# A change to a kernel

A Trainium2 kernel in raw Bass. Each change is traced through the code before it is run; then its result is given, and at the end why.

## The inputs

From the reference program:

~~~python
kernel_name = 'mk_vit_tower_d1_tok_img768_r4_3ce28e'
~~~

The reference program's inputs, by name, type and shape:

~~~text
x: float32 [64, 3, 64, 64]
L0_tok_gamma: float32 [3840]
L0_tok_beta: float32 [3840]
L0_tok_W: float32 [3840, 192]
L0_tok_b: float32 [192]
L0_attn_W_qkv: float32 [192, 576]
L0_attn_b_qkv: float32 [576]
L0_attn_W_proj: float32 [192, 192]
L0_attn_b_proj: float32 [192]
L0_attn_W_gp: float32 [192, 49]
L0_attn_alpha: float32 []
L0_ffn_v_w: float32 [192]
L0_ffn_v_b: float32 []
L0_ffn_gate_w: float32 [192, 8]
L0_ffn_gate_b: float32 [8]
L0_ffn_w1: float32 [8, 192, 768]
L0_ffn_b1: float32 [8, 768]
L0_ffn_w2: float32 [8, 768, 192]
L0_ffn_b2: float32 [8, 192]
L0_ffn_out_w: float32 [2, 192]
L0_ffn_out_b: float32 [192]
L0_ffn_bk_scale: float32 [192]
~~~

## The kernel

This version passes the check below. Parts that the changes do not touch are left out, as marked.

~~~python
from contextlib import ExitStack
import concourse.bass as bass
from concourse import mybir
F32 = mybir.dt.float32
BF16 = mybir.dt.bfloat16
I32 = mybir.dt.int32
U32 = mybir.dt.uint32
ACT = mybir.ActivationFunctionType
ALU = mybir.AluOpType
AX = mybir.AxisListType
P = 128
IMAGES, PLACES, D = 64, 16, 192
TOKENS = IMAGES * PLACES
TILES = TOKENS // P
HALF = TILES // 2
RING = 4
SPLIT = 2
HT = HALF * P
LO = 128
HI = D - LO
SHIFTS = 5
FEATURES = 3840
CHUNKS = 8
INNER = 6
EDGE = 96
CROWS = [P] * INNER + [EDGE] * 2
GROUPS = 49
VG = D + GROUPS
E, F = 8, 768
FC = F // P
FH = F // 2
TOP = 2
BLOCKS = (TOP * TOKENS - E) // P + E
BCOLS = BLOCKS + 1
FAR = 2 * TOP * TOKENS
EPS = 1e-5
SCALE = float(D) ** -0.5
C_ID, C_DIAG, C_TRI, C_ONE = 0, 128, 256, 384
C_MULT = 512
C_EXP = C_MULT + CHUNKS
C_THR = C_EXP + E
C_RESET = C_THR + E
C_BLK = C_RESET + E * TILES
C_BLK128 = C_BLK + BCOLS
C_TILE = C_BLK128 + BCOLS
C_PART = C_TILE + TOP * TILES
C_OFF = C_PART + 1
C_ALL = C_OFF + P
def tower(nc, pixels, mult_w, edge_w, gammas_betas, tok_b, wqkv, wpg, b_proj, alpha, gate, w1, w2, b2, spec_w, bk,
          consts, out):
    hn2_rows = nc.dram_tensor("hn2_rows", (TOKENS, D), F32, kind="Internal").ap()
    y_rows = nc.dram_tensor("y_rows", (TOP * TOKENS, D), F32, kind="Internal").ap()
    with ExitStack() as ctx:
        def sb(name, shape, dt=F32):
            return ctx.enter_context(nc.sbuf_tensor(name, shape, dt))
        def sem(name):
            return ctx.enter_context(nc.semaphore(name))
        bank = [ctx.enter_context(nc.psum_tensor(f"bank{i}", [P, 512], F32)) for i in range(5, 8)]
        psT = ctx.enter_context(nc.psum_tensor("psT", [P, 4, 512], F32))
        psE = ctx.enter_context(nc.psum_tensor("psE", [P, 512], F32))
        b0, b1, b2k, b3 = (psT[:, i, :] for i in range(4))
        b4 = psE[:, :]
        b5, b6, b7 = (t[:, :] for t in bank)
        cst = sb("cst", [P, C_ALL])
        X = sb("X", [P, CHUNKS, TOKENS])
        sizes = [2 * TOKENS, TOKENS, 2 * D, CHUNKS * (D + 1), SHIFTS * D, SHIFTS * D, TILES * D, D]
        early = sb("early", [P, max(sum(sizes), E * FC * D)])
        starts = [sum(sizes[:i]) for i in range(len(sizes) + 1)]
        part = [early[:, starts[i]:starts[i + 1]] for i in range(len(sizes))]
        Xsq = part[0].rearrange("p (a n) -> p a n", a=2)
# ... lines 71 to 74 left out
        bacc = part[5].rearrange("p (a n) -> p a n", a=SHIFTS)
        ttmp = part[6].rearrange("p (a n) -> p a n", a=TILES)
        colsum = part[7]
        w2s = early[:, 0:E * FC * D].rearrange("p (a n) -> p a n", n=D)
        gb = sb("gb", [P, 2, CHUNKS, SHIFTS])
        gam, bet = gb[:, 0], gb[:, 1]
        tokb = sb("tokb", [P, D])
        g_sb = sb("g_sb", [P, D])
        bw_sb = sb("bw_sb", [P, D])
        st = sb("st", [P, 12, TILES])
        h = sb("h", [P, TILES, D])
        hb = sb("hb", [P, TILES, D])
        hn = sb("hn", [P, TILES, D])
        bn6 = sb("bn6", [P, TILES, 6])
# ... lines 89 to 92 left out
        nmr = sb("nmr", [P, TILES])
        hnTa = sb("hnTa", [P, TOKENS])
        hnTb = sb("hnTb", [HI + 1, TOKENS])
        wqa = sb("wqa", [P, 3 * D])
        wqb = sb("wqb", [HI + 1, 3 * D])
        wpa = sb("wpa", [P, VG])
        wpb = sb("wpb", [HI, VG])
# ... lines 100 to 104 left out
        qk = sb("qk", [P, 4, TOKENS])
        q0, k0, q1, k1 = qk[:, 0], qk[:, 1], qk[0:HI, 2], qk[0:HI, 3]
        hg = qk[:, 0, 0:F]
        hT = qk[:, 1, 0:F].rearrange("p (c n) -> p c n", n=P)
        combT = qk[0:E, 2]
        vp = sb("vp", [P, TILES, D])
        gw = sb("gw", [P, TILES, GROUPS])
        gred = sb("gred", [P, 3, TILES])
        gwT = sb("gwT", [GROUPS, TOKENS])
        maps = sb("maps", [P, 4, TILES, P])
        gwm, tt, Aw, AT = (maps[:, i] for i in range(4))
        Wt = maps[:, :, :, :].rearrange("p a t n -> p (a t n)")[:, 0:RING * SHIFTS * D].rearrange(
            "p (a s n) -> p a s n", a=RING, s=SHIFTS)
# ... lines 118 to 133 left out
        M = sb("M", [P, TILES, E])
# ... lines 135 to 141 left out
        gidr = sb("gidr", [P, BCOLS], I32)
        offb = sb("offb", [P, P], BF16)
        offs = sb("offs", [P, TOP * TILES], BF16)
        ohoff = sb("ohoff", [P, TOP * TILES, P], BF16)
        ohblk = sb("ohblk", [P, TOP * TILES, BCOLS])
        tabr = sb("tabr", [P, TOP * TILES, 2, BCOLS], BF16)
        tab = sb("tab", [P, 5, BCOLS])
        gid = sb("gid", [P, BCOLS], I32)
        sid = sb("sid", [P, BCOLS], I32)
# ... lines 151 to 154 left out
        nblk = sb("nblk", [1, 2], I32)
        comb = sb("comb", [P, TILES, E])
        combt = sb("combt", [P, TOP, TILES, E])
        b2s = sb("b2s", [E, D])
        sw = sb("sw", [3, D])
        bks = sb("bks", [3, D])
        feat = sb("feat", [3, TOKENS])
        v2 = sb("v2", [P, PLACES])
        v2r = sb("v2r", [P, PLACES])
        add = sb("add", [P, PLACES, 2])
# ... lines 165 to 167 left out
        back = sb("back", [IMAGES, PLACES, 2])
        z = sb("z", [IMAGES, 2, PLACES])
        zz = sb("zz", [IMAGES, 4, PLACES])
        w1a = sb("w1a", [P, E, F])
        w1b = X[0:HI + 1, 0:E * F // TOKENS, :].rearrange("p a b -> p (a b)").rearrange("p (e f) -> p e f", e=E)
        xg = sb("xg", [P, D])
        xgTa = sb("xgTa", [P, P])
        xgTb = sb("xgTb", [HI + 1, P])
        ysb = sb("ysb", [P, D])
        yb = maps[:, :, :, :].rearrange("p a t n -> p (a t n)")[:, 0:TOP * TILES * D].rearrange(
            "p (j t d) -> p j t d", j=TOP, t=TILES)
        gate_ps = (b2k, b3)
        o_ps = ((b2k, b3), (b6, b5))
        vg = psT[:, 2:4, :].rearrange("p a (b n) -> p a b n", b=2)
        ident = cst[:, C_ID:C_ID + P]
        diag = cst[:, C_DIAG:C_DIAG + P]
        ones = cst[:, C_ONE:C_ONE + P]
        half = [slice(0, HALF), slice(HALF, TILES)]
        cols = [slice(0, HT), slice(HT, TOKENS)]
        names = """s_cst s_gb s_tokb s_qkv s_wp s_bpr s_alpha s_gate s_b2 s_sw s_w1a s_w1b s_w2 s_bk
            v_weff a_sq v_chain p_chain p_prod p_acc pe_w t_sum t_bias v_bias v_h p_hb pe_hT a_hT pe_qk av_qk a_q v_qk pe_vg a_vp a_gelu
            v_gsub a_gexp v_gw pe_gwT a_gwT pe_wvT a_wvT pe_wg a_wg
            pe_s pe_gw v_csub a_cexp v_A pe_AT a_AT pe_o v_h1 d_hn2 pe_h2T v_hT pe_gate v_v pe_vT a_vT d_v
            v_lsub a_lexp v_M pe_rank v_tabr pe_tab v_tab v_emap p_ones a_sig v_sig v_comb pe_combT v_feat d_feat v_sw
            a_combT d_gather pe_xT a_xgT pe_up0 pe_up1 a_ge pe_hgT v_hgT pe_y v_y d_scatter pe_base v_base
            d_yb0 d_yb1 d_yb2 d_yb3 v_out d_out p_gidx p_sidx p_pass p_col v_sq p_done p_spread v_cmul a_Aw a_hn v_nmr v_offs p_off v_hnb a_off v_var a_sd""".split()
        S = {n: sem(n) for n in dict.fromkeys(names)}
        d_x = [sem(f"d_x{c}") for c in range(CHUNKS)]
        d_w = [sem(f"d_w{c}") for c in range(CHUNKS)]
        block = ctx.enter_context(nc.Block())
        @block.sync
        def _(sp):
            sp.dma_start(cst[:, :], consts).then_inc(S["s_cst"], 16)
            sp.dma_start(gb[:, :, :, :], gammas_betas).then_inc(S["s_gb"], 16)
            for c in range(CHUNKS):
                k = CROWS[c]
                if c < INNER:
                    if c >= RING:
                        sp.wait_ge(S["v_weff"], c - RING + 1)
                        sp.wait_ge(S["p_prod"], c - RING + 1)
                    sp.dma_start(Wt[:, c % RING, :, :], mult_w[c]).then_inc(d_w[c], 16)
                else:
                    sp.dma_start(We[:, c - INNER, :], edge_w[c - INNER]).then_inc(d_w[c], 16)
                sp.dma_start(X[0:k, c, :], pixels[c, 0:k, :]).then_inc(d_x[c], 16)
            sp.dma_start(tokb[:, :], tok_b.partition_broadcast(P)).then_inc(S["s_tokb"], 16)
            sp.dma_start(wqa[:, :], wqkv[0:LO]).then_inc(S["s_qkv"], 16)
            sp.dma_start(wqb[:, :], wqkv[LO:]).then_inc(S["s_qkv"], 16)
            sp.dma_start(wpa[:, :], wpg[0:LO]).then_inc(S["s_wp"], 16)
            sp.dma_start(wpb[:, :], wpg[LO:]).then_inc(S["s_wp"], 16)
            sp.dma_start(bpr[:, :], b_proj.partition_broadcast(P)).then_inc(S["s_bpr"], 16)
            sp.dma_start(sig[:, 0:1], alpha.partition_broadcast(P)).then_inc(S["s_alpha"], 16)
            sp.dma_start(wgate[:, :], gate[0:LO]).then_inc(S["s_gate"], 16)
            sp.dma_start(wgateb[:, :], gate[LO:]).then_inc(S["s_gate"], 16)
            sp.dma_start(b2s[:, :], b2).then_inc(S["s_b2"], 16)
            sp.dma_start(sw[:, :], spec_w).then_inc(S["s_sw"], 16)
            sp.dma_start(bks[:, :], bk.partition_broadcast(3)).then_inc(S["s_bk"], 16)
            sp.dma_start(w1a[:, :, :], w1[:, 0:LO, :].rearrange("e p f -> p e f")).then_inc(S["s_w1a"], 16)
            sp.wait_ge(S["t_sum"], 1)
            sp.dma_start(w1b, w1[:, LO:, :].rearrange("e p f -> p e f")).then_inc(S["s_w1b"], 16)
            sp.wait_ge(S["v_h"], 2)
            sp.wait_ge(S["t_bias"], 1)
            sp.dma_start(w2s[:, :, :], w2.rearrange("e (c p) d -> p (e c) d", p=P)).then_inc(S["s_w2"], 16)
            for f in range(2):
                sp.wait_ge(S["v_hnb"], f + 3)
                sp.wait_ge(S["a_hn"], (f + 3) * (HALF - SPLIT))
                sp.dma_start(hn2_rows[f * HT:(f + 1) * HT].rearrange("(t p) d -> p t d", p=P),
                             hn[:, half[f], :]).then_inc(S["d_hn2"], 16)
            sp.wait_ge(S["a_vT"], 1)
            for d in range(2):
                sp.dma_start(v2[d * IMAGES:(d + 1) * IMAGES, :],
                             vT[:, :].rearrange("t (b n) -> t b n", n=PLACES)).then_inc(S["d_v"], 16)
            sp.wait_ge(S["v_feat"], 1)
            for r in range(2):
                sp.dma_start(feat[r:r + 1, :].rearrange("r (b n) -> r b n", n=PLACES),
                             z[:, r, :]).then_inc(S["d_feat"], 16)
            sp.wait_ge(S["p_done"], 1)
            for q in range(4):
                sp.dma_start(yb[:, 0, 2 * q:2 * q + 2, :],
                             y_rows[2 * q * P:(2 * q + 2) * P].rearrange("(t p) d -> p t d", p=P)
                             ).then_inc(S[f"d_yb{q}"], 16)
                sp.dma_start(yb[:, 1, 2 * q:2 * q + 2, :],
                             y_rows[TOKENS + 2 * q * P:TOKENS + (2 * q + 2) * P].rearrange("(t p) d -> p t d", p=P)
                             ).then_inc(S[f"d_yb{q}"], 16)
            for q in range(4):
                sp.wait_ge(S["v_out"], 2 * q + 2)
                sp.dma_start(out[2 * q * P:(2 * q + 2) * P].rearrange("(t p) d -> p t d", p=P),
                             hb[:, 2 * q:2 * q + 2, :]).then_inc(S["d_out"], 16)
            sp.wait_ge(S["d_out"], 64)
        @block.gpsimd
        def _(pool):
            pool.memset(hnTb[HI:HI + 1, :], 1.0).then_inc(S["p_ones"], 1)
            pool.memset(xgTb[HI:HI + 1, :], 1.0).then_inc(S["p_ones"], 1)
            pool.memset(feat[:, :], 1.0).then_inc(S["p_ones"], 1)
            pool.wait_ge(S["p_ones"], 3)
            pool.wait_ge(S["s_gb"], 16)
            for c in range(CHUNKS):
                pool.wait_ge(d_w[c], 16)
# ... lines 265 to 285 left out
            for i in range(1, SHIFTS):
                pool.wait_ge(S["p_acc"], CHUNKS + i - 1)
                pool.tensor_tensor(bacc[:, 0, :], bacc[:, 0, :], bacc[:, i, :], ALU.add).then_inc(S["p_acc"], 1)
            pool.wait_ge(S["v_weff"], CHUNKS)
            pool.tensor_tensor(colsum, weff[:, 0, 0:D], weff[:, 1, 0:D], ALU.add).then_inc(S["p_col"], 1)
            for c in range(2, CHUNKS):
                pool.wait_ge(S["p_col"], c - 1)
                k = CROWS[c]
                pool.tensor_tensor(colsum[0:k], colsum[0:k], weff[0:k, c, 0:D], ALU.add).then_inc(S["p_col"], 1)
            pool.wait_ge(S["s_bpr"], 16)
            for f in range(2):
                pool.wait_ge(S["v_h"], f + 1)
                pool.tensor_tensor(hb[:, half[f], :], h[:, half[f], :],
                                   bpr[:, :].unsqueeze(1).broadcast_to([P, HALF, D]),
                                   ALU.add).then_inc(S["p_hb"], 1)
            pool.wait_ge(S["v_tab"], 1)
            pool.wait_ge(S["v_emap"], 1)
            pool.wait_ge(S["d_hn2"], 32)
            m = pool.value_load(nblk[0:1, 1:2], min_val=TOP * TOKENS // P - 2, max_val=BLOCKS - 2)
            last_row = pool.to_reg(TOP * TOKENS - 1)
            def gather(b):
                pool.tensor_copy(cur[:, 0:1], gid[:, bass.ds(b, 1)]).then_inc(S["p_gidx"], 1)
                pool.wait_ge(S["p_gidx"], b + 1)
                pool.sem_inc(S["p_pass"], 1)
                pool.indirect_dma_start(xg[:, :], None, hn2_rows,
                                        bass.IndirectOffsetOnAxis(cur[:, 0:1], 0)
                                        ).then_inc(S["d_gather"], 16)
            def scatter(b):
                pool.wait_ge(S["v_y"], b + 1)
                pool.sem_inc(S["p_pass"], 1)
                pool.tensor_copy(cur[:, 1:2], sid[:, bass.ds(b, 1)]).then_inc(S["p_sidx"], 1)
                pool.wait_ge(S["p_sidx"], b + 1)
                pool.sem_inc(S["p_pass"], 1)
                pool.indirect_dma_start(y_rows, bass.IndirectOffsetOnAxis(cur[:, 1:2], 0), ysb[:, :], None,
                                        bounds_check=last_row, oob_is_err=False
                                        ).then_inc(S["d_scatter"], 16)
# ... lines 322 to 327 left out
                pool.sem_inc(S["p_pass"], 1)
# ... lines 329 to 333 left out
            pool.sem_inc(S["p_done"], 1)
        @block.scalar
        def _(act):
# ... lines 337 to 344 left out
            def deviation(f, turn):
                act.wait_ge(S["v_var"], turn)
                act.activation(sd[:, half[f]], var[:, half[f]], ACT.Sqrt).then_inc(S["a_sd"], 1)
            def norm_rows(src, f):
                for t in range(f * HALF + SPLIT, (f + 1) * HALF):
                    act.activation(hn[:, t, :], src[:, t, :], ACT.Identity, bias=nmr[:, t:t + 1],
                                   scale=rstd[:, t:t + 1]).then_inc(S["a_hn"], 1)
# ... lines 352 to 393 left out
            for f in range(2):
                act.wait_ge(S["pe_h2T"], f + 1)
                act.activation(hnTa[:, cols[f]], (b7, b4)[f], ACT.Copy).then_inc(S["a_hT"], 1)
            act.wait_ge(S["v_lsub"], 1)
            act.activation(pr[:, :, :], lg[:, :, :], ACT.Exp).then_inc(S["a_lexp"], 1)
            act.wait_ge(S["pe_vT"], 1)
            act.activation(vT[:, :], b4[0:TILES, 0:P], ACT.Copy).then_inc(S["a_vT"], 1)
            for f in range(2):
                act.wait_ge(S["pe_combT"], f + 1)
                act.activation(combT[:, cols[f]], (b5, b6)[f][0:E, :], ACT.Copy).then_inc(S["a_combT"], 1)
            act.wait_ge(S["v_emap"], 1)
            n = act.value_load(nblk[0:1, 0:1], min_val=TOP * TOKENS // P, max_val=BLOCKS)
            def take_x():
                act.activation(xgTa[:, :], b7[:, 0:P], ACT.Copy).then_inc(S["a_xgT"], 1)
                act.activation(xgTb[0:HI, :], b7[0:HI, P:2 * P], ACT.Copy).then_inc(S["a_xgT"], 1)
            def gelu(part):
                act.activation(hg[:, part * FH:(part + 1) * FH], (b0, b1)[part][:, 0:FH],
                               ACT.Gelu_apprx_tanh).then_inc(S["a_ge"], 1)
            act.wait_ge(S["pe_xT"], 1)
            act.wait_ge(S["p_ones"], 3)
            take_x()
            act.wait_ge(S["pe_up0"], 1)
            gelu(0)
            act.wait_ge(S["pe_up1"], 1)
            gelu(1)
            act.wait_ge(S["pe_xT"], 2)
            take_x()
            with act.Fori(1, n) as i:
                act.wait_ge(S["pe_up0"], i + 1)
                act.wait_ge(S["pe_hgT"], i * 2)
                gelu(0)
                act.wait_ge(S["pe_up1"], i + 1)
                gelu(1)
                act.wait_ge(S["pe_xT"], i + 2)
                take_x()
        @block.vector
        def _(dve):
            count = [0]
            def link(ins):
                count[0] += 1
                ins.then_inc(S["v_chain"], 1)
                dve.wait_ge(S["v_chain"], count[0])
            dve.wait_ge(S["s_cst"], 16)
            dve.tensor_copy(weff[:, :, D:D + 1], cst[:, C_MULT:C_MULT + CHUNKS].unsqueeze(2))
            dve.tensor_copy(offb[:, :], cst[:, C_OFF:C_OFF + P])
            dve.wait_ge(S["s_gb"], 16)
            def sum_squares(c):
                k = CROWS[c]
                dve.wait_ge(S["a_sq"], c + 1)
                mult = cst[0:k, C_MULT + c:C_MULT + c + 1]
                if c == 0:
                    ins = dve.tensor_scalar(sqsum[:, :], Xsq[:, 0, :], mult, None, ALU.mult)
                else:
                    dve.wait_ge(S["v_sq"], c)
                    ins = dve.scalar_tensor_tensor(sqsum[0:k], Xsq[0:k, c % 2, :], mult, sqsum[0:k], ALU.mult, ALU.add)
                ins.then_inc(S["v_sq"], 1)
# ... lines 450 to 476 left out
            dve.tensor_scalar(st[:, 5, :], st[:, 2, :], EPS, None, ALU.add).then_inc(S["v_var"], 1)
# ... lines 478 to 500 left out
                dve.tensor_scalar(var[:, half[f]], mv[:, half[f], 1], EPS, None, ALU.add).then_inc(S["v_var"], 1)
# ... lines 502 to 505 left out
                dve.sem_inc(S["v_nmr"], 1)
# ... lines 507 to 626 left out
            link(dve.tensor_copy(slots[:, 1, :], sloti[:, 1, :]))
            dve.tensor_copy(offs[:, :], slots[:, 1, :])
            link(dve.tensor_tensor(slots[:, 2, :], slots[:, 0, :], slots[:, 1, :], ALU.subtract))
            JT = TOP * TILES
            dve.tensor_tensor(ohoff[:, :, :], offs[:, :].unsqueeze(2).broadcast_to([P, JT, P]),
                              offb[:, :].unsqueeze(1).broadcast_to([P, JT, P]), ALU.is_equal)
            link(dve.tensor_tensor(ohblk[:, :, :], slots[:, 2, :].unsqueeze(2).broadcast_to([P, JT, BCOLS]),
# ... lines 634 to 683 left out
            link(dve.scalar_tensor_tensor(z[:, 1, :], zz[:, 1, :], -1.0, zz[:, 3, :], ALU.mult, ALU.mult))
            link(dve.tensor_scalar(z[:, :, :], z[:, :, :], -10.0, 10.0, ALU.max, ALU.min))
            dve.sem_inc(S["v_feat"], 1)
            n = dve.value_load(nblk[0:1, 0:1], min_val=TOP * TOKENS // P, max_val=BLOCKS)
            def take(b):
                for part in range(2):
                    dve.wait_ge(S["pe_hgT"], b * 2 + part + 1)
                    dve.tensor_copy(hT[:, 3 * part:3 * part + 3, :].rearrange("p c n -> p (c n)"),
                                    (b2k, b3)[part][:, 0:FH]).then_inc(S["v_hgT"], 1)
                dve.wait_ge(S["pe_y"], b + 1)
            take(0)
            dve.tensor_copy(ysb[:, :], b4[:, 0:D]).then_inc(S["v_y"], 1)
            with dve.Fori(1, n) as i:
                take(i)
                dve.wait_ge(S["d_scatter"], i * 16)
                dve.tensor_copy(ysb[:, :], b4[:, 0:D]).then_inc(S["v_y"], 1)
            for t in range(TILES):
                q = t // 2
                if t % 2 == 0:
                    dve.wait_ge(S["pe_base"], q + 1)
                    pb = (b0, b1, b5, b6)[q].rearrange("p (b n) -> p b n", b=2)[:, :, 0:D]
                    dve.tensor_tensor(hb[:, t:t + 2, :], pb, hb[:, t:t + 2, :], ALU.add).then_inc(S["v_base"], 1)
            for t in range(TILES):
                q = t // 2
                dve.wait_ge(S["v_base"], q + 1)
                if t % 2 == 0:
                    dve.wait_ge(S[f"d_yb{q}"], 32)
# ... lines 711 to 715 left out
        def _(pe):
            tview = psT[:, :, :].rearrange("p a (b n) -> p a b n", b=2)
            def tok(t):
                return slice(t * P, (t + 1) * P)
# ... lines 720 to 736 left out
            V = 2 * D
# ... lines 738 to 740 left out
            pe.transpose(b7[0:HI, 256 + LO:256 + D + 1], wqb[:, V + LO:V + D],
                         ident[0:HI + 1, 0:HI + 1]).then_inc(S["pe_wvT"], 1)
            pe.wait_ge(S["a_wvT"], 2)
            pe.wait_ge(S["s_wp"], 32)
            pe.matmul(b7[:, 0:VG], wvTa[:, 0:LO], wpa[:, :], start=True, stop=False)
            pe.matmul(b7[:, 0:VG], wvTb[:, 0:LO], wpb[:, :], start=False, stop=True)
            pe.matmul(b7[0:HI + 1, 256:256 + VG], wvTa[:, LO:D + 1], wpa[:, :], start=True, stop=False,
                      skip_group_check=True)
            pe.matmul(b7[0:HI + 1, 256:256 + VG], wvTb[:, LO:D + 1], wpb[:, :], start=False, stop=True,
                      skip_group_check=True).then_inc(S["pe_wg"], 1)
            pe.wait_ge(S["a_wg"], 2)
            pe.wait_ge(S["p_ones"], 3)
            for f in range(2):
                pe.wait_ge(S["v_hnb"], f + 1)
                pe.wait_ge(S["a_hn"], (f + 1) * (HALF - SPLIT))
                for t in range(HALF):
                    pe.transpose((b7, b4)[f][:, tok(t)], hn[:, f * HALF + t, 0:LO], ident)
# ... lines 758 to 760 left out
            for f in range(2):
# ... lines 762 to 775 left out
                for t in range(HALF):
                    dst = vg[:, t // 2, t % 2, 0:VG]
                    T = f * HALF + t
# ... lines 779 to 781 left out
            for f in range(2):
                pe.wait_ge(S["a_q"], 2 * f + 2)
                pe.wait_ge(S["v_qk"], f + 1)
                for t in range(HALF):
                    T = f * HALF + t
# ... lines 787 to 796 left out
            for f in range(2):
                pe.wait_ge(S["a_gwT"], f + 1)
                for t in range(HALF):
                    T = f * HALF + t
                    mm = pe.matmul((b6, b5)[f][:, tok(t)], gwT[:, tok(T)], gwT[:, tok(T)], start=True, stop=True)
                mm.then_inc(S["pe_gw"], 1)
            for f in range(2):
# ... lines 804 to 809 left out
                for t in range(HALF):
                    T = f * HALF + t
# ... lines 812 to 815 left out
            for f in range(2):
# ... lines 817 to 825 left out
                for t in range(HALF):
                    T = f * HALF + t
# ... lines 828 to 837 left out
            pe.matmul(b3[:, 256:256 + E * TILES], cst[:, C_TRI:C_TRI + P], mo, start=True,
                      stop=True).then_inc(S["pe_rank"], 1)
            pe.wait_ge(S["v_tabr"], 1)
            JT = TOP * TILES
# ... lines 842 to 847 left out
                for t in range(HALF):
                    mm = pe.transpose((b5, b6)[f][0:E, tok(t)], comb[:, f * HALF + t, :], ident)
                mm.then_inc(S["pe_combT"], 1)
            pe.wait_ge(S["s_w1a"], 16)
            pe.wait_ge(S["s_w1b"], 16)
            pe.wait_ge(S["s_w2"], 16)
            pe.wait_ge(S["v_emap"], 1)
            n = pe.value_load(nblk[0:1, 0:1], min_val=TOP * TOKENS // P, max_val=BLOCKS)
            def expert(b):
                return pe.value_load(emap[0:1, bass.ds(b, 1)], min_val=0, max_val=E - 1)
            first = expert(0)
            last_expert = pe.alloc_register("last_expert")
            pe.reg_mov(last_expert, first)
            def turn_x():
                pe.transpose(b7[:, 0:P], xg[:, 0:LO], ident)
                pe.transpose(b7[0:HI, P:2 * P], xg[:, LO:D], ident).then_inc(S["pe_xT"], 1)
            def up(part, e):
                dst = (b0, b1)[part][:, 0:FH]
                fs = slice(part * FH, (part + 1) * FH)
                pe.matmul(dst, xgTa[:, :], w1a[:, bass.ds(e, 1), fs], start=True, stop=False)
                pe.matmul(dst, xgTb[:, :], w1b[:, bass.ds(e, 1), fs], start=False,
                          stop=True).then_inc(S[f"pe_up{part}"], 1)
            def turn_h():
                for c in range(FC):
                    part = c // 3
                    mm = pe.transpose((b2k, b3)[part][:, (c % 3) * P:(c % 3 + 1) * P], hg[:, c * P:(c + 1) * P],
                                      ident)
                    if c % 3 == 2:
                        mm.then_inc(S["pe_hgT"], 1)
            def down(e):
                for c in range(FC):
                    mm = pe.matmul(b4[:, 0:D], hT[:, c, :], w2s[:, bass.ds(e * FC + c, 1), :], start=(c == 0),
                                   stop=(c == FC - 1))
                mm.then_inc(S["pe_y"], 1)
            pe.wait_ge(S["d_gather"], 16)
            pe.wait_ge(S["a_vT"], 1)
            turn_x()
            pe.wait_ge(S["a_xgT"], 2)
            up(0, first)
            up(1, first)
            pe.wait_ge(S["d_gather"], 32)
            turn_x()
            with pe.Fori(1, n) as i:
                e_down = pe.snap(last_expert, min_val=0, max_val=E - 1)
                e_up = expert(i)
                pe.reg_mov(last_expert, e_up)
                pe.wait_ge(S["a_xgT"], i * 2 + 2)
                pe.wait_ge(S["a_ge"], i * 2)
                up(0, e_up)
                pe.wait_ge(S["v_tab"], 1)
                turn_h()
                up(1, e_up)
                pe.wait_ge(S["d_gather"], i * 16 + 32)
                turn_x()
                pe.wait_ge(S["v_hgT"], i * 2)
                down(e_down)
            pe.wait_ge(S["a_ge"], n * 2)
            turn_h()
            pe.wait_ge(S["v_hgT"], n * 2)
            down(pe.snap(last_expert, min_val=0, max_val=E - 1))
            pe.wait_ge(S["a_combT"], 2)
            pe.wait_ge(S["s_b2"], 16)
            pe.wait_ge(S["v_sw"], 1)
            pe.wait_ge(S["d_feat"], 32)
# ... lines 912 to 917 left out
def constants():
    import numpy as np
    c = np.zeros((P, C_ALL), np.float32)
    p = np.arange(P)
    c[:, C_ID:C_ID + P] = np.eye(P)
    c[:, C_DIAG:C_DIAG + P] = p[:, None] // PLACES == p[None, :] // PLACES
    c[:, C_TRI:C_TRI + P] = p[:, None] < p[None, :]
    c[:, C_ONE:C_ONE + P] = 1
    u = np.arange(16)
    side = (u < 15).astype(np.float32) + (u > 0)
    mult = np.broadcast_to((1 + side[:, None] + side[None, :])[:, :, None], (16, 16, 3)).reshape(INNER, P)
    c[:, C_MULT:C_MULT + INNER] = mult.T
    c[:EDGE, C_MULT + INNER:C_MULT + CHUNKS] = 1
    c[:, C_EXP:C_EXP + E] = np.arange(E)
    c[:, C_THR:C_THR + E] = np.arange(E) * P
    c[:, C_RESET:C_RESET + E * TILES] = np.arange(E * TILES) % TILES != 0
    c[:, C_BLK:C_BLK + BCOLS] = np.arange(BCOLS)
    c[:, C_BLK128:C_BLK128 + BCOLS] = np.arange(BCOLS) * P
    c[:, C_TILE:C_TILE + TOP * TILES] = np.arange(TOP * TILES)
    c[:, C_PART] = p + 1
    c[:, C_OFF:C_OFF + P] = p
    return c
def lay_pixels(x):
    import numpy as np
    x = np.asarray(x)
    padded = np.pad(x, ((0, 0), (0, 0), (1, 1), (1, 1)))
    a = np.zeros((CHUNKS, P, TOKENS), x.dtype)
    a[:INNER] = x.reshape(64, 3, 4, 16, 4, 16).transpose(3, 5, 1, 0, 2, 4).reshape(INNER, P, TOKENS)
    inner = padded[:, :, 1:65, 1:65]
    rows = lambda z: z.reshape(64, 3, 4, 16, 4).transpose(3, 1, 0, 2, 4).reshape(48, TOKENS)
    colm = lambda z: z.reshape(64, 3, 4, 4, 16).transpose(4, 1, 0, 2, 3).reshape(48, TOKENS)
    left = rows(padded[:, :, 1:65, 0:64:16])
    right = rows(padded[:, :, 1:65, 17:66:16])
    above = colm(padded[:, :, 0:64:16, 1:65])
    below = colm(padded[:, :, 17:66:16, 1:65])
    a[INNER, :EDGE] = np.concatenate([left, right])
    a[INNER + 1, :EDGE] = np.concatenate([above, below])
    return a
# ... lines 956 to 968 left out
def kernel(**inputs):
# ... lines 970 to 974 left out
    w_in, w_edge = lay_rows(g["L0_tok_W"])
    def vec(v):
        a, b = lay_rows(v)
        full = _np.zeros((CHUNKS, P, SHIFTS), v.dtype)
        full[:INNER] = a[..., 0]
        full[INNER:, :EDGE, 0] = b[..., 0]
        return full.transpose(1, 0, 2)
    qkv = _np.concatenate([g["L0_attn_W_qkv"], g["L0_attn_b_qkv"][None]])
    qkv = _np.concatenate([qkv[:, 0:LO], qkv[:, D:D + LO], qkv[:, LO:D], qkv[:, D + LO:]], 1)
    wpg = _np.concatenate([g["L0_attn_W_proj"], g["L0_attn_W_gp"]], 1)
    gate = _np.concatenate([_np.concatenate([g["L0_ffn_gate_w"], g["L0_ffn_v_w"][:, None]], 1),
                            _np.concatenate([g["L0_ffn_gate_b"], g["L0_ffn_v_b"].reshape(1)])[None]])
    w1 = _np.concatenate([g["L0_ffn_w1"], g["L0_ffn_b1"][:, None]], 1)
    spec = _np.concatenate([g["L0_ffn_out_w"], g["L0_ffn_out_b"][None]])
    laid = {
        "pixels": lay_pixels(g["x"]), "mult_w": w_in, "edge_w": w_edge,
        "gammas_betas": _np.stack([vec(g["L0_tok_gamma"]), vec(g["L0_tok_beta"])], 1), "tok_b": g["L0_tok_b"], "wqkv": qkv, "wpg": wpg,
        "b_proj": g["L0_attn_b_proj"], "alpha": g["L0_attn_alpha"].reshape(1), "gate": gate, "w1": w1,
        "w2": g["L0_ffn_w2"], "b2": g["L0_ffn_b2"], "spec_w": spec, "bk": g["L0_ffn_bk_scale"], "consts": constants(),
    }
    nc = _bacc.Bacc("TRN2", target_bir_lowering=False, num_devices=1)
    arrays, args = {}, []
    for name, a in laid.items():
        a = _np.ascontiguousarray(a)
        arrays[f"in_{name}_dram"] = a
        args.append(nc.dram_tensor(f"in_{name}_dram", a.shape, _mybir.dt.from_np(a.dtype), kind="ExternalInput").ap())
    args.append(nc.dram_tensor("out_0_dram", (TOKENS, D), _mybir.dt.float32, kind="ExternalOutput").ap())
# ... lines 1002 to 1005 left out
~~~

## The check

Each version is built for the chip and then run in the instruction-level simulator with its race detector on. The run must end, and the outputs must be finite and agree with the reference within bounds. A version can fail by a data race, a semaphore race, a deadlock, NaN or inf, wrong values, a read of memory that it has not written, or a refusal by the build. The simulator fills memory that was never written with NaN and refuses most reads of bytes that still belong to an earlier tile.

## Change 1, to the kernel above

~~~diff
--- before.py
+++ after.py
@@ -2,6 +2,7 @@
 import concourse.bass as bass
 from concourse import mybir
 F32 = mybir.dt.float32
+F32R = mybir.dt.float32r
 BF16 = mybir.dt.bfloat16
 I32 = mybir.dt.int32
 U32 = mybir.dt.uint32
@@ -33,6 +34,8 @@
 BLOCKS = (TOP * TOKENS - E) // P + E
 BCOLS = BLOCKS + 1
 FAR = 2 * TOP * TOKENS
+RAW = 2
+BR = 96
 EPS = 1e-5
 SCALE = float(D) ** -0.5
 C_ID, C_DIAG, C_TRI, C_ONE = 0, 128, 256, 384
@@ -46,7 +49,7 @@
 C_PART = C_TILE + TOP * TILES
 C_OFF = C_PART + 1
 C_ALL = C_OFF + P
-def tower(nc, pixels, mult_w, edge_w, gammas_betas, tok_b, wqkv, wpg, b_proj, alpha, gate, w1, w2, b2, spec_w, bk,
+def tower(nc, pixels, mult_w, edge_w, gammas_betas, tok_b, wqkv, wpg, b_proj, alpha, gate, w1, bias1, w2, b2, spec_w, bk,
           consts, out):
     hn2_rows = nc.dram_tensor("hn2_rows", (TOKENS, D), F32, kind="Internal").ap()
     y_rows = nc.dram_tensor("y_rows", (TOP * TOKENS, D), F32, kind="Internal").ap()
@@ -62,9 +65,18 @@
         b4 = psE[:, :]
         b5, b6, b7 = (t[:, :] for t in bank)
         cst = sb("cst", [P, C_ALL])
-        X = sb("X", [P, CHUNKS, TOKENS])
         sizes = [2 * TOKENS, TOKENS, 2 * D, CHUNKS * (D + 1), SHIFTS * D, SHIFTS * D, TILES * D, D]
-        early = sb("early", [P, max(sum(sizes), E * FC * D)])
+        with nc.sbuf_tensor("X", [P, CHUNKS, TOKENS], F32) as X, nc.sbuf_tensor("early", [P, sum(sizes)], F32) as early:
+            pass
+        w1bl = sb("w1bl", [HI + 2, E, F], F32R)
+        shared = sb("shared", [P, TOP * TILES * (P // 2 + BCOLS + BCOLS)])
+        raw = shared[:, 0:RAW * F].rearrange("p (a f) -> p a f", a=RAW)
+        w1bh = sb("w1bh", [P, E, F], F32R)
+        w1ah = sb("w1ah", [P, E, F], F32R)
+        w1al = sb("w1al", [P, E, F], F32R)
+        b1r = sb("b1r", [BR, E * F // BR])
+        b1h = sb("b1h", [BR, E * F // BR], F32R)
+        b1l = sb("b1l", [BR, E * F // BR], F32R)
         starts = [sum(sizes[:i]) for i in range(len(sizes) + 1)]
         part = [early[:, starts[i]:starts[i + 1]] for i in range(len(sizes))]
         Xsq = part[0].rearrange("p (a n) -> p a n", a=2)
@@ -75,14 +87,17 @@
         bacc = part[5].rearrange("p (a n) -> p a n", a=SHIFTS)
         ttmp = part[6].rearrange("p (a n) -> p a n", a=TILES)
         colsum = part[7]
-        w2s = early[:, 0:E * FC * D].rearrange("p (a n) -> p a n", n=D)
         gb = sb("gb", [P, 2, CHUNKS, SHIFTS])
         gam, bet = gb[:, 0], gb[:, 1]
         tokb = sb("tokb", [P, D])
         g_sb = sb("g_sb", [P, D])
         bw_sb = sb("bw_sb", [P, D])
         st = sb("st", [P, 12, TILES])
-        h = sb("h", [P, TILES, D])
+        takes = [4 * TILES * P, TILES * D, TILES * D, TILES * GROUPS, TOKENS, 3 * D]
+        attn = sb("attn", [P, max(sum(takes), E * FC * D)])
+        spot = [attn[:, sum(takes[:i]):sum(takes[:i + 1])] for i in range(len(takes))]
+        w2s = attn[:, 0:E * FC * D].rearrange("p (a n) -> p a n", n=D)
+        h = spot[1].rearrange("p (t d) -> p t d", t=TILES)
         hb = sb("hb", [P, TILES, D])
         hn = sb("hn", [P, TILES, D])
         bn6 = sb("bn6", [P, TILES, 6])
@@ -93,7 +108,7 @@
         nmr = sb("nmr", [P, TILES])
         hnTa = sb("hnTa", [P, TOKENS])
         hnTb = sb("hnTb", [HI + 1, TOKENS])
-        wqa = sb("wqa", [P, 3 * D])
+        wqa = spot[5]
         wqb = sb("wqb", [HI + 1, 3 * D])
         wpa = sb("wpa", [P, VG])
         wpb = sb("wpb", [HI, VG])
@@ -107,11 +122,11 @@
         hg = qk[:, 0, 0:F]
         hT = qk[:, 1, 0:F].rearrange("p (c n) -> p c n", n=P)
         combT = qk[0:E, 2]
-        vp = sb("vp", [P, TILES, D])
-        gw = sb("gw", [P, TILES, GROUPS])
+        vp = spot[2].rearrange("p (t d) -> p t d", t=TILES)
+        gw = spot[3].rearrange("p (t g) -> p t g", t=TILES)
         gred = sb("gred", [P, 3, TILES])
-        gwT = sb("gwT", [GROUPS, TOKENS])
-        maps = sb("maps", [P, 4, TILES, P])
+        gwT = spot[4][0:GROUPS]
+        maps = spot[0].rearrange("p (a t n) -> p a t n", a=4, t=TILES)
         gwm, tt, Aw, AT = (maps[:, i] for i in range(4))
         Wt = maps[:, :, :, :].rearrange("p a t n -> p (a t n)")[:, 0:RING * SHIFTS * D].rearrange(
             "p (a s n) -> p a s n", a=RING, s=SHIFTS)
@@ -142,9 +157,10 @@
         gidr = sb("gidr", [P, BCOLS], I32)
         offb = sb("offb", [P, P], BF16)
         offs = sb("offs", [P, TOP * TILES], BF16)
-        ohoff = sb("ohoff", [P, TOP * TILES, P], BF16)
-        ohblk = sb("ohblk", [P, TOP * TILES, BCOLS])
-        tabr = sb("tabr", [P, TOP * TILES, 2, BCOLS], BF16)
+        JH, JB = TOP * TILES * P // 2, TOP * TILES * BCOLS
+        ohoff = shared[:, 0:JH].bitcast(BF16).rearrange("p (r n) -> p r n", n=P)
+        ohblk = shared[:, JH:JH + JB].rearrange("p (r n) -> p r n", n=BCOLS)
+        tabr = shared[:, JH + JB:JH + 2 * JB].bitcast(BF16).rearrange("p (r a n) -> p r a n", a=2, n=BCOLS)
         tab = sb("tab", [P, 5, BCOLS])
         gid = sb("gid", [P, BCOLS], I32)
         sid = sb("sid", [P, BCOLS], I32)
@@ -158,7 +174,7 @@
         b2s = sb("b2s", [E, D])
         sw = sb("sw", [3, D])
         bks = sb("bks", [3, D])
-        feat = sb("feat", [3, TOKENS])
+        feat = qk[0:3, 3]
         v2 = sb("v2", [P, PLACES])
         v2r = sb("v2r", [P, PLACES])
         add = sb("add", [P, PLACES, 2])
@@ -168,14 +184,13 @@
         back = sb("back", [IMAGES, PLACES, 2])
         z = sb("z", [IMAGES, 2, PLACES])
         zz = sb("zz", [IMAGES, 4, PLACES])
-        w1a = sb("w1a", [P, E, F])
-        w1b = X[0:HI + 1, 0:E * F // TOKENS, :].rearrange("p a b -> p (a b)").rearrange("p (e f) -> p e f", e=E)
         xg = sb("xg", [P, D])
-        xgTa = sb("xgTa", [P, P])
-        xgTb = sb("xgTb", [HI + 1, P])
+        xah = sb("xah", [P, P], F32R)
+        xal = sb("xal", [P, P], F32R)
+        xbb = sb("xbb", [P, P], F32R)
+        xbh = sb("xbh", [P, P], F32R)
         ysb = sb("ysb", [P, D])
-        yb = maps[:, :, :, :].rearrange("p a t n -> p (a t n)")[:, 0:TOP * TILES * D].rearrange(
-            "p (j t d) -> p j t d", j=TOP, t=TILES)
+        yb = attn[:, 0:TOP * TILES * D].rearrange("p (j t d) -> p j t d", j=TOP, t=TILES)
         gate_ps = (b2k, b3)
         o_ps = ((b2k, b3), (b6, b5))
         vg = psT[:, 2:4, :].rearrange("p a (b n) -> p a b n", b=2)
@@ -184,15 +199,16 @@
         ones = cst[:, C_ONE:C_ONE + P]
         half = [slice(0, HALF), slice(HALF, TILES)]
         cols = [slice(0, HT), slice(HT, TOKENS)]
-        names = """s_cst s_gb s_tokb s_qkv s_wp s_bpr s_alpha s_gate s_b2 s_sw s_w1a s_w1b s_w2 s_bk
+        names = """s_cst s_gb s_tokb s_qkv s_wp s_bpr s_alpha s_gate s_b2 s_sw d_b1 d_bias s_w2 s_bk
             v_weff a_sq v_chain p_chain p_prod p_acc pe_w t_sum t_bias v_bias v_h p_hb pe_hT a_hT pe_qk av_qk a_q v_qk pe_vg a_vp a_gelu
             v_gsub a_gexp v_gw pe_gwT a_gwT pe_wvT a_wvT pe_wg a_wg
             pe_s pe_gw v_csub a_cexp v_A pe_AT a_AT pe_o v_h1 d_hn2 pe_h2T v_hT pe_gate v_v pe_vT a_vT d_v
             v_lsub a_lexp v_M pe_rank v_tabr pe_tab v_tab v_emap p_ones a_sig v_sig v_comb pe_combT v_feat d_feat v_sw
-            a_combT d_gather pe_xT a_xgT pe_up0 pe_up1 a_ge pe_hgT v_hgT pe_y v_y d_scatter pe_base v_base
-            d_yb0 d_yb1 d_yb2 d_yb3 v_out d_out p_gidx p_sidx p_pass p_col v_sq p_done p_spread v_cmul a_Aw a_hn v_nmr v_offs p_off v_hnb a_off v_var a_sd""".split()
+            a_combT d_gather pe_xT a_xh pe_up0 pe_up1 a_ge pe_hgT v_hgT pe_y v_y d_scatter pe_base v_base
+            d_yb0 d_yb1 d_yb2 d_yb3 v_out d_out p_gidx p_sidx p_pass p_col v_sq p_done p_hi p_lo p_b1 v_xl v_cmul a_Aw a_hn v_nmr v_offs p_off v_hnb a_off v_var a_sd""".split()
         S = {n: sem(n) for n in dict.fromkeys(names)}
         d_x = [sem(f"d_x{c}") for c in range(CHUNKS)]
+        d_raw = [sem(f"d_raw{i}") for i in range(RAW)]
         d_w = [sem(f"d_w{c}") for c in range(CHUNKS)]
         block = ctx.enter_context(nc.Block())
         @block.sync
@@ -221,21 +237,34 @@
             sp.dma_start(b2s[:, :], b2).then_inc(S["s_b2"], 16)
             sp.dma_start(sw[:, :], spec_w).then_inc(S["s_sw"], 16)
             sp.dma_start(bks[:, :], bk.partition_broadcast(3)).then_inc(S["s_bk"], 16)
-            sp.dma_start(w1a[:, :, :], w1[:, 0:LO, :].rearrange("e p f -> p e f")).then_inc(S["s_w1a"], 16)
+            sp.dma_start(b1r[:, :], bias1).then_inc(S["d_b1"], 16)
             sp.wait_ge(S["t_sum"], 1)
-            sp.dma_start(w1b, w1[:, LO:, :].rearrange("e p f -> p e f")).then_inc(S["s_w1b"], 16)
-            sp.wait_ge(S["v_h"], 2)
-            sp.wait_ge(S["t_bias"], 1)
-            sp.dma_start(w2s[:, :, :], w2.rearrange("e (c p) d -> p (e c) d", p=P)).then_inc(S["s_w2"], 16)
+            for c in range(2 * E):
+                if c >= RAW:
+                    sp.wait_ge(S["p_lo"], c - RAW + 1)
+                for i in range(2):
+                    row = LO if c >= E else i * HI
+                    sp.dma_start(raw[i * HI:(i + 1) * HI, c % RAW, :],
+                                 w1[c % E, row:row + HI, :]).then_inc(d_raw[c % RAW], 16)
             for f in range(2):
                 sp.wait_ge(S["v_hnb"], f + 3)
                 sp.wait_ge(S["a_hn"], (f + 3) * (HALF - SPLIT))
                 sp.dma_start(hn2_rows[f * HT:(f + 1) * HT].rearrange("(t p) d -> p t d", p=P),
                              hn[:, half[f], :]).then_inc(S["d_hn2"], 16)
+            sp.wait_ge(S["pe_o"], 2)
+            sp.wait_ge(S["p_hb"], 2)
+            def second_weights(e):
+                sp.dma_start(w2s[:, e * FC:(e + 1) * FC, :],
+                             w2[e].rearrange("(c p) d -> p c d", p=P)).then_inc(S["s_w2"], 16)
+            for e in range(2):
+                second_weights(e)
             sp.wait_ge(S["a_vT"], 1)
             for d in range(2):
                 sp.dma_start(v2[d * IMAGES:(d + 1) * IMAGES, :],
                              vT[:, :].rearrange("t (b n) -> t b n", n=PLACES)).then_inc(S["d_v"], 16)
+            for e in range(2, E):
+                second_weights(e)
+            sp.wait_ge(S["p_ones"], 3)
             sp.wait_ge(S["v_feat"], 1)
             for r in range(2):
                 sp.dma_start(feat[r:r + 1, :].rearrange("r (b n) -> r b n", n=PLACES),
@@ -256,9 +285,9 @@
         @block.gpsimd
         def _(pool):
             pool.memset(hnTb[HI:HI + 1, :], 1.0).then_inc(S["p_ones"], 1)
-            pool.memset(xgTb[HI:HI + 1, :], 1.0).then_inc(S["p_ones"], 1)
-            pool.memset(feat[:, :], 1.0).then_inc(S["p_ones"], 1)
-            pool.wait_ge(S["p_ones"], 3)
+            pool.wait_ge(S["p_ones"], 1)
+            pool.memset(xbh[HI:P, :].bitcast(F32), 1.0).then_inc(S["p_ones"], 1)
+            pool.wait_ge(S["p_ones"], 2)
             pool.wait_ge(S["s_gb"], 16)
             for c in range(CHUNKS):
                 pool.wait_ge(d_w[c], 16)
@@ -298,6 +327,30 @@
                 pool.tensor_tensor(hb[:, half[f], :], h[:, half[f], :],
                                    bpr[:, :].unsqueeze(1).broadcast_to([P, HALF, D]),
                                    ALU.add).then_inc(S["p_hb"], 1)
+            pool.wait_ge(S["p_hb"], 2)
+            pool.wait_ge(S["d_b1"], 16)
+            pool.tensor_copy(b1h[:, :], b1r[:, :]).then_inc(S["p_b1"], 1)
+            pool.wait_ge(S["p_b1"], 1)
+            pool.tensor_tensor(b1l[:, :], b1r[:, :], b1h[:, :].bitcast(F32), ALU.subtract).then_inc(S["p_b1"], 1)
+            pool.wait_ge(S["p_b1"], 2)
+            pool.wait_ge(S["t_bias"], 1)
+            for i, b in enumerate((b1h, b1l)):
+                pool.dma_start(w1bl[HI + i:HI + i + 1].rearrange("o e f -> o (e f)").rearrange(
+                    "o (p n) -> o p n", p=BR), b[:, :]).then_inc(S["d_bias"], 16)
+            for c in range(2 * E):
+                e = c % E
+                if c > 0:
+                    pool.wait_ge(S["p_lo"], c)
+                pool.wait_ge(d_raw[c % RAW], 32 * (c // RAW + 1))
+                hi = (w1ah if c < E else w1bh)[:, e, :]
+                pool.tensor_copy(hi, raw[:, c % RAW, :]).then_inc(S["p_hi"], 1)
+                pool.wait_ge(S["p_hi"], c + 1)
+                k = P if c < E else HI
+                pool.tensor_tensor((w1al if c < E else w1bl)[0:k, e, :], raw[0:k, c % RAW, :],
+                                   hi[0:k].bitcast(F32), ALU.subtract).then_inc(S["p_lo"], 1)
+            pool.wait_ge(S["pe_o"], 2)
+            pool.wait_ge(S["p_lo"], 2 * E)
+            pool.memset(feat[:, :], 1.0).then_inc(S["p_ones"], 1)
             pool.wait_ge(S["v_tab"], 1)
             pool.wait_ge(S["v_emap"], 1)
             pool.wait_ge(S["d_hn2"], 32)
@@ -403,29 +456,31 @@
                 act.activation(combT[:, cols[f]], (b5, b6)[f][0:E, :], ACT.Copy).then_inc(S["a_combT"], 1)
             act.wait_ge(S["v_emap"], 1)
             n = act.value_load(nblk[0:1, 0:1], min_val=TOP * TOKENS // P, max_val=BLOCKS)
-            def take_x():
-                act.activation(xgTa[:, :], b7[:, 0:P], ACT.Copy).then_inc(S["a_xgT"], 1)
-                act.activation(xgTb[0:HI, :], b7[0:HI, P:2 * P], ACT.Copy).then_inc(S["a_xgT"], 1)
+            def high_x(b):
+                act.activation(xah[:, :], b7[:, 0:P], ACT.Copy).then_inc(S["a_xh"], 1)
+                act.activation(xbb[0:HI, :], b7[0:HI, P:2 * P], ACT.Copy).then_inc(S["a_xh"], 1)
+                act.wait_ge(S["a_xh"], b * 3 + 2)
+                act.activation(xbh[0:HI, :], xbb[0:HI, :].bitcast(F32), ACT.Copy).then_inc(S["a_xh"], 1)
             def gelu(part):
                 act.activation(hg[:, part * FH:(part + 1) * FH], (b0, b1)[part][:, 0:FH],
                                ACT.Gelu_apprx_tanh).then_inc(S["a_ge"], 1)
             act.wait_ge(S["pe_xT"], 1)
-            act.wait_ge(S["p_ones"], 3)
-            take_x()
+            act.wait_ge(S["p_ones"], 2)
+            high_x(0)
             act.wait_ge(S["pe_up0"], 1)
             gelu(0)
+            act.wait_ge(S["pe_xT"], 2)
+            high_x(1)
             act.wait_ge(S["pe_up1"], 1)
             gelu(1)
-            act.wait_ge(S["pe_xT"], 2)
-            take_x()
             with act.Fori(1, n) as i:
                 act.wait_ge(S["pe_up0"], i + 1)
                 act.wait_ge(S["pe_hgT"], i * 2)
                 gelu(0)
+                act.wait_ge(S["pe_xT"], i + 2)
+                high_x(i + 1)
                 act.wait_ge(S["pe_up1"], i + 1)
                 gelu(1)
-                act.wait_ge(S["pe_xT"], i + 2)
-                take_x()
         @block.vector
         def _(dve):
             count = [0]
@@ -627,6 +682,7 @@
             link(dve.tensor_copy(slots[:, 1, :], sloti[:, 1, :]))
             dve.tensor_copy(offs[:, :], slots[:, 1, :])
             link(dve.tensor_tensor(slots[:, 2, :], slots[:, 0, :], slots[:, 1, :], ALU.subtract))
+            dve.wait_ge(S["p_lo"], 2 * E)
             JT = TOP * TILES
             dve.tensor_tensor(ohoff[:, :, :], offs[:, :].unsqueeze(2).broadcast_to([P, JT, P]),
                               offb[:, :].unsqueeze(1).broadcast_to([P, JT, P]), ALU.is_equal)
@@ -684,19 +740,33 @@
             link(dve.scalar_tensor_tensor(z[:, 1, :], zz[:, 1, :], -1.0, zz[:, 3, :], ALU.mult, ALU.mult))
             link(dve.tensor_scalar(z[:, :, :], z[:, :, :], -10.0, 10.0, ALU.max, ALU.min))
             dve.sem_inc(S["v_feat"], 1)
-            n = dve.value_load(nblk[0:1, 0:1], min_val=TOP * TOKENS // P, max_val=BLOCKS)
-            def take(b):
+            m = dve.value_load(nblk[0:1, 1:2], min_val=TOP * TOKENS // P - 2, max_val=BLOCKS - 2)
+            def low_x(b):
+                dve.wait_ge(S["a_xh"], b * 3 + 2)
+                dve.tensor_tensor(xal[:, :], b7[:, 0:P], xah[:, :].bitcast(F32), ALU.subtract)
+                dve.tensor_tensor(xbb[HI:P, :], b7[0:HI, P:2 * P], xbb[0:HI, :].bitcast(F32),
+                                  ALU.subtract).then_inc(S["v_xl"], 1)
+            def take_h(b):
                 for part in range(2):
                     dve.wait_ge(S["pe_hgT"], b * 2 + part + 1)
                     dve.tensor_copy(hT[:, 3 * part:3 * part + 3, :].rearrange("p c n -> p (c n)"),
                                     (b2k, b3)[part][:, 0:FH]).then_inc(S["v_hgT"], 1)
+            def take_y(b):
                 dve.wait_ge(S["pe_y"], b + 1)
-            take(0)
-            dve.tensor_copy(ysb[:, :], b4[:, 0:D]).then_inc(S["v_y"], 1)
-            with dve.Fori(1, n) as i:
-                take(i)
-                dve.wait_ge(S["d_scatter"], i * 16)
                 dve.tensor_copy(ysb[:, :], b4[:, 0:D]).then_inc(S["v_y"], 1)
+            low_x(0)
+            low_x(1)
+            take_h(0)
+            low_x(2)
+            take_y(0)
+            with dve.Fori(0, m) as i:
+                take_h(i + 1)
+                low_x(i + 3)
+                dve.wait_ge(S["d_scatter"], i * 16 + 16)
+                take_y(i + 1)
+            take_h(m + 1)
+            dve.wait_ge(S["d_scatter"], m * 16 + 16)
+            take_y(m + 1)
             for t in range(TILES):
                 q = t // 2
                 if t % 2 == 0:
@@ -749,7 +819,7 @@
             pe.matmul(b7[0:HI + 1, 256:256 + VG], wvTb[:, LO:D + 1], wpb[:, :], start=False, stop=True,
                       skip_group_check=True).then_inc(S["pe_wg"], 1)
             pe.wait_ge(S["a_wg"], 2)
-            pe.wait_ge(S["p_ones"], 3)
+            pe.wait_ge(S["p_ones"], 2)
             for f in range(2):
                 pe.wait_ge(S["v_hnb"], f + 1)
                 pe.wait_ge(S["a_hn"], (f + 1) * (HALF - SPLIT))
@@ -848,9 +918,9 @@
                 for t in range(HALF):
                     mm = pe.transpose((b5, b6)[f][0:E, tok(t)], comb[:, f * HALF + t, :], ident)
                 mm.then_inc(S["pe_combT"], 1)
-            pe.wait_ge(S["s_w1a"], 16)
-            pe.wait_ge(S["s_w1b"], 16)
-            pe.wait_ge(S["s_w2"], 16)
+            pe.wait_ge(S["p_lo"], 2 * E)
+            pe.wait_ge(S["d_bias"], 32)
+            pe.wait_ge(S["s_w2"], 16 * E)
             pe.wait_ge(S["v_emap"], 1)
             n = pe.value_load(nblk[0:1, 0:1], min_val=TOP * TOKENS // P, max_val=BLOCKS)
             def expert(b):
@@ -861,11 +931,16 @@
             def turn_x():
                 pe.transpose(b7[:, 0:P], xg[:, 0:LO], ident)
                 pe.transpose(b7[0:HI, P:2 * P], xg[:, LO:D], ident).then_inc(S["pe_xT"], 1)
-            def up(part, e):
+            def up(part, e, b):
                 dst = (b0, b1)[part][:, 0:FH]
                 fs = slice(part * FH, (part + 1) * FH)
-                pe.matmul(dst, xgTa[:, :], w1a[:, bass.ds(e, 1), fs], start=True, stop=False)
-                pe.matmul(dst, xgTb[:, :], w1b[:, bass.ds(e, 1), fs], start=False,
+                pe.matmul(dst, xah[:, :], w1ah[:, bass.ds(e, 1), fs], start=True, stop=False)
+                pe.matmul(dst, xah[:, :], w1al[:, bass.ds(e, 1), fs], start=False, stop=False)
+                pe.matmul(dst, xbh[0:HI + 2, :], w1bl[:, bass.ds(e, 1), fs], start=False, stop=False)
+                if part == 0:
+                    pe.wait_ge(S["v_xl"], b + 1)
+                pe.matmul(dst, xal[:, :], w1ah[:, bass.ds(e, 1), fs], start=False, stop=False)
+                pe.matmul(dst, xbb[:, :], w1bh[:, bass.ds(e, 1), fs], start=False,
                           stop=True).then_inc(S[f"pe_up{part}"], 1)
             def turn_h():
                 for c in range(FC):
@@ -882,21 +957,21 @@
             pe.wait_ge(S["d_gather"], 16)
             pe.wait_ge(S["a_vT"], 1)
             turn_x()
-            pe.wait_ge(S["a_xgT"], 2)
-            up(0, first)
-            up(1, first)
+            pe.wait_ge(S["a_xh"], 3)
+            up(0, first, 0)
+            up(1, first, 0)
             pe.wait_ge(S["d_gather"], 32)
             turn_x()
             with pe.Fori(1, n) as i:
                 e_down = pe.snap(last_expert, min_val=0, max_val=E - 1)
                 e_up = expert(i)
                 pe.reg_mov(last_expert, e_up)
-                pe.wait_ge(S["a_xgT"], i * 2 + 2)
+                pe.wait_ge(S["a_xh"], i * 3 + 3)
+                up(0, e_up, i)
                 pe.wait_ge(S["a_ge"], i * 2)
-                up(0, e_up)
                 pe.wait_ge(S["v_tab"], 1)
                 turn_h()
-                up(1, e_up)
+                up(1, e_up, i)
                 pe.wait_ge(S["d_gather"], i * 16 + 32)
                 turn_x()
                 pe.wait_ge(S["v_hgT"], i * 2)
@@ -984,12 +1059,12 @@
     wpg = _np.concatenate([g["L0_attn_W_proj"], g["L0_attn_W_gp"]], 1)
     gate = _np.concatenate([_np.concatenate([g["L0_ffn_gate_w"], g["L0_ffn_v_w"][:, None]], 1),
                             _np.concatenate([g["L0_ffn_gate_b"], g["L0_ffn_v_b"].reshape(1)])[None]])
-    w1 = _np.concatenate([g["L0_ffn_w1"], g["L0_ffn_b1"][:, None]], 1)
     spec = _np.concatenate([g["L0_ffn_out_w"], g["L0_ffn_out_b"][None]])
     laid = {
         "pixels": lay_pixels(g["x"]), "mult_w": w_in, "edge_w": w_edge,
         "gammas_betas": _np.stack([vec(g["L0_tok_gamma"]), vec(g["L0_tok_beta"])], 1), "tok_b": g["L0_tok_b"], "wqkv": qkv, "wpg": wpg,
-        "b_proj": g["L0_attn_b_proj"], "alpha": g["L0_attn_alpha"].reshape(1), "gate": gate, "w1": w1,
+        "b_proj": g["L0_attn_b_proj"], "alpha": g["L0_attn_alpha"].reshape(1), "gate": gate, "w1": g["L0_ffn_w1"],
+        "bias1": g["L0_ffn_b1"].reshape(BR, E * F // BR),
         "w2": g["L0_ffn_w2"], "b2": g["L0_ffn_b2"], "spec_w": spec, "bk": g["L0_ffn_bk_scale"], "consts": constants(),
     }
     nc = _bacc.Bacc("TRN2", target_bir_lowering=False, num_devices=1)
~~~

### Trace

1. Diff in order.
 - X and `early` are opened and closed in one `with`. w1bl, shared (raw, ohoff, ohblk, tabr), w1bh, w1ah, w1al, b1r/b1h/b1l are allocated after it.
 - `attn` holds maps, h, vp, gw, gwT, wqa, later w2s and yb. `feat` becomes qk slot 3.
 - xah, xal, xbb, xbh (F32R) replace xgTa/xgTb. Semaphores are renamed; d_raw is added.
 - SP streams w1 through raw and loads w2s per expert. Pool splits weights into high and low parts. ACT gets `high_x`, DVE gets `low_x` and a rearranged tail, PE gets five-matmul `up` and a moved a_ge wait.
 - The host passes w1 and bias1 separately.

2. Addresses relative to X. X is 32768 B. sizes sum to 2048+1024+384+1544+960+960+1536+192 = 8648 floats = 34592 B, so `early` ends at 67360. If released space is handed out again from X's start: w1bl 0–24576, shared (16·112 floats = 7168 B) to 31744, w1bh to 56320, w1ah to 80896, w1al to 105472. The bias tensors and everything later lie beyond `early`. Only raw, shared, w1bl, w1bh and w1ah alias.

3. Space. Removed or folded tensors plus the old X and early come to 143136 B; the new set is 106240 + attn 36864 (9216 floats, above the takes total of 9160) + 2048 = 145152 B. Growth is 2016 B. The printed rest is near 54.5 KB, but some allocations are left out, so the total cannot be formed; no overflow is indicated.

4. Can raw overwrite live X? raw spans 24576–30720, chunks 6 and 7. SP issues it after `sp.wait_ge(S["t_sum"], 1)`. The old w1b covered chunks 0–5 under that wait. The place that increments t_sum is left out; it names the sums over all chunks, but chunks 6–7 are a residual risk. w1bh, w1ah and bias rows of w1bl follow Pool's p_hb 2 (hence v_h 2) and `t_bias`, exactly the pair that gated the old w2s over all of `early`.

5. raw ring. Slot c%2 gets two DMAs of 16, so Pool waits 32·(c//2+1): 32, 32, 64, ..., 256 at c=14, 15. SP at c=2 waits p_lo 1, at c=15 waits 14, which is the completion of c-2. Pool's `wait_ge(S["p_hi"], c + 1)` orders the subtract after the copy. For c<8 the halves are rows 0–63 and 64–127; for c≥8 both halves are rows 128–191, so w1bh is duplicated, while w1bl takes only 0:64. No slot is reused early.

6. Bias rows. b1 is 8·768 = 6144 = 96·64. Rows 64 and 65 of w1bl receive b1h and b1l by DMAs issued from Pool. The Trainium skill's DMA page says a float32r destination always casts and that casting needs SWDGE; Pool is the right issuer. The [1,96,64] against [96,64] shape has the same form as the feat copy. PE waits d_bias 32.

7. Is every byte of the new matmul operands written? xbh 0–63 by ACT, 64–127 by `memset(... bitcast(F32), 1.0)`; PE reads 0:66. xbb 0–63 by ACT and 64–127 by DVE. The terms are ah·wh, ah·wl, bh·bwl plus both biases, al·wh, and (bh+bl)·bwh. Only low·low is dropped, which is tiny. Both operands are F32R in each matmul, N=384 fits one bank. The memset is of 1.0, exact after rounding. DVE's subtract has one PSUM and one SBUF input, both at partition 0, output at 64; this meets the single PSUM input rule.

8. p_ones. hnTb gives 1, xbh 2, feat 3 after pe_o 2 and p_lo 16. PE and ACT wait 2, neither needing feat. SP waits 3 before feat rows 0–1 are written. k1 in slot 3 is last read by PE before pe_o 2; combT is slot 2, hg and hT slots 0 and 1. feat is clear.

9. attn. Wt is 3840 floats, under the 4096 of maps, so wqa at 8584 is safe. w2s experts 0–1 cover 0–2304, inside maps, after pe_o 2; gwm, tt and Aw feed AT, which pe_o consumed. Experts 2–7 come after a_vT and cover h, vp, gw, gwT, wqa; a_vT follows gating, hence the second normalisation, and p_hb 2 closes Pool's read of h. yb overwrites w2s only after p_done, and the last scatter's v_y follows the last down. Closed on printed lines, though some readers are left out.

10. shared. `dve.wait_ge(S["p_lo"], 2 * E)` precedes ohoff, so raw is finished. 1024+384+384 = 1792 floats matches its size, and tabr's 768 bf16 elements fit 384 words.

11. Startup cycles? Pool's split waits v_h, t_bias, d_b1 and d_raw; none needs DVE's later p_lo wait. SP leaves the raw loop when Pool progresses, then hn2, pe_o, a_vT, p_ones 3, v_feat. PE's waits p_lo 16, d_bias 32, s_w2 128 need nothing that PE does later. No cycle.

12. Expert loop prologue. PE turn_x(0), a_xh 3, up(0), mid-wait v_xl 1, up(1), turn_x(1). b7 is rewritten after a_xh 3 (ACT's reads) and v_xl 1 (DVE's). DVE waits a_xh 3b+2, so both ACT reads of b7 finish before DVE's: no bank collision. high_x(1) waits pe_xT 2, after both ups, so xah and xbb are free.

13. `up(0, e_up, i)` now precedes the a_ge 2i wait: is b0 still being read by gelu(0) of block i-1? PE waits a_xh 3i+3, and ACT runs gelu(0) of i-1 before high_x(i); ScalarE is strict FIFO per the Trainium skill's TensorE page. At i=1, a_xh 6 implies gelu(0) of block 0. b1 is covered by a_ge 2i before up(1). Closed.

14. Loop liveness. At i=1: low_x(1) comes before take_h(0) on DVE, so v_xl 2 arrives; turn_h follows a_ge 2; turn_x(2) needs gather(2); v_hgT 2 then down(0). low_x(2) needs pe_xT 3, issued before down. At a middle j, take_y(j) follows low_x(j+2), which needs gather(j+2), before scatter(j) in the pool's look-ahead; those lines are partly left out, but PE's gather demand is unchanged. b4 is protected: v_hgT for take_h(1) follows take_y(0).

15. Last trip. m = n-2. PE turns 0..n; ACT does 0, 1, 2..n; DVE does 0, 1, 2, then 3..m+2 = n. take_h and take_y run 0..n-1. ysb waits d_scatter (i+1)·16 before block i+1, the old rule. Counts agree.

16. Weighing. No fault was established. The riskiest new access is up(0) on b0 before the a_ge wait, closed by `act`'s new order and `wait_ge(S["a_xh"], i * 3 + 3)`. Remaining doubt lies in t_sum for chunks 6–7, a left-out reader of the aliased memory, and the builder's treatment of F32R bitcasts. The forecast is a pass.

Verdict before the run: it passes the check (chance of passing: 75 in 100).

### Result

The version passed the check.

## Why change 1 passed

A near version failed with a data race:

~~~text
RaceCondition: Single-core race (core 0)
WRITE(shared) without proper synchronization with prior op READ(shared) which is Pool instruction #69, but this WRITE is only synchronized with Pool instructions through #35.
Prior Instruction I-329 :  PL TensorTensor wait:S[p_hi]>=15 out=[dt.float32r@w1bl_set+4608:[[6144, 64], [1, 768]]] in=[dt.float32@shared_set:[[1792, 64], [1, 768]], dt.float32@w1bh_set+4608:[[6144, 64], [1, 768]]] op=AluOpType.subtract  update:S[p_lo]++1
[cut]
~~~

From that version to this one:

~~~diff
--- before.py
+++ after.py
@@ -457,8 +457,9 @@
             act.wait_ge(S["v_emap"], 1)
             n = act.value_load(nblk[0:1, 0:1], min_val=TOP * TOKENS // P, max_val=BLOCKS)
-            def high_x():
+            def high_x(b):
                 act.activation(xah[:, :], b7[:, 0:P], ACT.Copy).then_inc(S["a_xh"], 1)
                 act.activation(xbb[0:HI, :], b7[0:HI, P:2 * P], ACT.Copy).then_inc(S["a_xh"], 1)
-                act.activation(xbh[0:HI, :], b7[0:HI, P:2 * P], ACT.Copy).then_inc(S["a_xh"], 1)
+                act.wait_ge(S["a_xh"], b * 3 + 2)
+                act.activation(xbh[0:HI, :], xbb[0:HI, :].bitcast(F32), ACT.Copy).then_inc(S["a_xh"], 1)
             def gelu(part):
                 act.activation(hg[:, part * FH:(part + 1) * FH], (b0, b1)[part][:, 0:FH],
@@ -466,9 +467,9 @@
             act.wait_ge(S["pe_xT"], 1)
             act.wait_ge(S["p_ones"], 2)
-            high_x()
+            high_x(0)
             act.wait_ge(S["pe_up0"], 1)
             gelu(0)
             act.wait_ge(S["pe_xT"], 2)
-            high_x()
+            high_x(1)
             act.wait_ge(S["pe_up1"], 1)
             gelu(1)
@@ -478,5 +479,5 @@
                 gelu(0)
                 act.wait_ge(S["pe_xT"], i + 2)
-                high_x()
+                high_x(i + 1)
                 act.wait_ge(S["pe_up1"], i + 1)
                 gelu(1)
@@ -682,4 +683,5 @@
             dve.tensor_copy(offs[:, :], slots[:, 1, :])
             link(dve.tensor_tensor(slots[:, 2, :], slots[:, 0, :], slots[:, 1, :], ALU.subtract))
+            dve.wait_ge(S["p_lo"], 2 * E)
             JT = TOP * TILES
             dve.tensor_tensor(ohoff[:, :, :], offs[:, :].unsqueeze(2).broadcast_to([P, JT, P]),
~~~

The easiest place to break was the shared scratch. `raw` is `shared[:, 0:RAW * F]`, floats 0 to 1535. `ohoff` takes floats 0 to 1023, `ohblk` 1024 to 1407 and `tabr` 1408 to 1791, so all three tables overlap the weight staging. Pool reads `raw`, and DVE builds the tables on its own instruction stream.

The line that keeps it right is `dve.wait_ge(S["p_lo"], 2 * E)` before `ohoff`. Each subtract, the last reader of its slot, increments p_lo, so 16 means every read has ended. It also covers SP's raw DMAs, since Pool waits on d_raw before reading.

The near version lacked this wait. Its `high_x` lines differ too, but they touch only b7, xah, xbb and xbh, not shared. Its message names a Pool subtract that waits p_hi>=15, so c=14 and e=6 (offset 4608 = 6·768), reading shared from offset 0, which is slot 0. The WRITE(shared) was synchronized with Pool only through #35, while the read is #69. The writer is cut; likely it is the DVE write of `ohoff`, the first table write after the missing wait.

The rule, engines run independently unless a semaphore orders them, is the Trainium skill's architecture page; the instance is from the message. On a chip the overwrite could corrupt weights or tables (not run).

The trace in hindsight. The forecast was right. Step 10 decided it: it quotes the p_lo wait ahead of `ohoff` and concludes that raw is finished, which is what the near version's message turns on. Step 16 ranked up(0) on b0 as the riskiest access instead, though step 13 closes that one soundly. Steps 4, 9 and 14 rest partly on left-out lines: the t_sum increment, some readers of attn, and part of the gather and scatter loop. The result settles, for the simulator and build, the open doubts over t_sum and chunks 6 and 7, left-out readers of the aliased memory, and the F32R bitcasts; the total space, which step 3 could not form, also fits.

To carry over. When separate buffers are folded into one scratch with staging that another engine reads, check that the first write of the new tenant waits on the count of the last staging read, here 2·E = 16 on p_lo.
